# A change to a kernel

A Trainium2 kernel in Tile for eight cores. Each change is traced through the code before it is run; then its result is given, and at the end why.

## The inputs

From the reference program:

~~~python
kernel_name = 'mk_seq_postln_d1_jaxref_r8_41af75'
~~~

The reference program's inputs, by name, type and shape, before any split over the cores:

~~~text
L0_attn_hidden_states: bfloat16 [8, 512, 128]
L0_attn_W_in: bfloat16 [512, 128]
L0_attn_conv_w: bfloat16 [256, 4]
L0_attn_conv_b: bfloat16 [256]
L0_attn_log_dt: bfloat16 [256]
L0_attn_log_A_real: bfloat16 [256, 8]
L0_attn_A_imag: bfloat16 [256, 8]
L0_attn_C_re: bfloat16 [256, 8]
L0_attn_C_im: bfloat16 [256, 8]
L0_attn_D: bfloat16 [256]
L0_attn_W_out: bfloat16 [128, 256]
L0_ffn_gate_w: bfloat16 [8, 128]
L0_ffn_gate_b: bfloat16 [8]
L0_ffn_expert_bias: bfloat16 [8]
L0_ffn_w1: bfloat16 [8, 128, 512]
L0_ffn_b1: bfloat16 [8, 512]
L0_ffn_w2: bfloat16 [8, 512, 128]
L0_ffn_b2: bfloat16 [8, 128]
~~~

## The kernel

This version passes the check below.

~~~python
import ml_dtypes
import numpy as np
import concourse.bass as bass
import concourse.tile as tile
from concourse import mybir
from concourse.replica_groups import get_cc_xor_peer_info
BF = mybir.dt.bfloat16
F16 = mybir.dt.float16
F32 = mybir.dt.float32
AF = mybir.ActivationFunctionType
ALU = mybir.AluOpType
AX = mybir.AxisListType
ET = mybir.EngineType
GROUPS = [list(range(8))]
CORES = ("core_a", "core_b", "hbm")
MAGIC = 12582912.0
TWO_PI = 6.283185
ACT_EXPERTS = (0, 2)
BIAS_EXPERTS = (4, 6)
DVE_EXPERTS = (1, 3, 5, 7)
def input_shard_spec():
    spec = {"L0_attn_hidden_states": (CORES, None, None)}
    for n in ("log_dt", "D"):
        spec["L0_attn_" + n] = (CORES,)
    for n in ("log_A_real", "A_imag", "C_re", "C_im"):
        spec["L0_attn_" + n] = (CORES, None)
    return spec
def _tables():
    t = np.arange(512)
    p = np.arange(128)
    ph = 2 * np.pi * np.outer(t + 0.5, t + 0.5) / 1024
    fwd = np.stack([np.cos(ph), np.sin(ph)]).reshape(2, 4, 128, 512)
    fwd = fwd.transpose(2, 0, 1, 3).reshape(128, 8 * 512)
    ph = 2 * np.pi * np.outer(t + 0.5, t + 1.0) / 1024
    inv = np.stack([np.cos(ph), np.sin(ph)]).reshape(2, 4, 128, 512) / 512
    inv = inv.transpose(2, 0, 1, 3).reshape(128, 8 * 512)
    ident = np.eye(128)
    mask = (p[:, None] // 4 == np.arange(32)[None]).astype(float)
    upper = (p[:, None] < p[None]).astype(float)
    center = ident - 1.0 / 128
    e512 = np.tile(512.0 * np.arange(8) - 2048, (128, 4))
    small = np.concatenate([ident, mask, upper, center, e512], 1)
    tie = np.tile(-np.arange(8) * 2.0 ** -20, (128, 1))
    slot = 512.0 * np.arange(8)[None] - 2048 + p[:, None]
    f32c = np.concatenate([tie, slot], 1)
    bf = ml_dtypes.bfloat16
    return fwd.astype(bf), inv.astype(bf), small.astype(bf), f32c.astype(np.float32)
def kernel(tc, ins, outs):
    nc = tc.nc
    g = {k.split("_", 2)[2]: v for k, v in ins.items()}
    out = outs[0]
    fwd_np, inv_np, small_np, f32_np = _tables()
    fwd_d = nc.inline_tensor(fwd_np, name="dftmat")
    inv_d = nc.inline_tensor(inv_np, name="idftmat")
    small_d = nc.inline_tensor(small_np, name="smallc")
    f32_d = nc.inline_tensor(f32_np, name="f32c")
    mm = nc.tensor.matmul
    tr = nc.tensor.transpose
    act = nc.scalar.activation
    V, P = nc.vector, nc.gpsimd
    tt, ts, ptt, stt = V.tensor_tensor, V.tensor_scalar, P.tensor_tensor, V.scalar_tensor_tensor
    with (tc.sbuf_pool(name="cst", bufs=1) as cp, tc.sbuf_pool(name="wrk", bufs=2) as wp,
          tc.psum_pool(name="psa", bufs=5) as pa, tc.psum_pool(name="psb", bufs=3) as pb, tc.manual_schedule(engines={ET.PE, ET.DVE, ET.Activation, ET.SP})):
        def sb(shape, dt, name):
            return cp.tile(shape, dt, name=name)
        def ps(name, dt=F32, pool=pa):
            return pool.tile([128, 512 if dt == F32 else 1024], dt, tag="a" if pool is pa else "b", name=name)
        small = sb([128, 448], BF, "small")
        ident, mask = small[:, 0:128], small[:, 128:160]
        upper, center, e512 = small[:, 160:288], small[:, 288:416], small[0:1, 416:448]
        f32c = sb([128, 16], F32, "f32c")
        lp = sb([128, 3], BF, "lp")
        Ai = sb([128, 2], BF, "Ai")
        CC = sb([128, 2, 2], BF, "CC")
        drow = sb([1, 32], BF, "drow")
        x = sb([128, 4, 128], BF, "x")
        win = sb([128, 4, 128], BF, "win")
        cw = sb([128, 2, 4], BF, "cw")
        cb = sb([1, 256], BF, "cb")
        cs = sb([128, 8, 512], BF, "cs")
        ci = sb([128, 8, 512], BF, "ci")
        wout = sb([128, 256], BF, "wout")
        w1 = sb([128, 8, 512], BF, "w1")
        w2 = sb([128, 8, 4, 128], BF, "w2")
        b1 = sb([128, 8, 4], BF, "b1")
        b1r = sb([1, 4096], BF, "b1r")
        b2r = sb([1, 1024], BF, "b2r")
        gw = sb([8, 128], BF, "gw")
        gbr = sb([128, 16], BF, "gbr")
        it = sb([128, 28], F32, "it")
        iu = sb([128, 132], F32, "iu")
        slots = sb([128, 8, 128], F16, "slots")
        sdma, adma, pdma = nc.sync.dma_start, nc.scalar.dma_start, nc.gpsimd.dma_start
        def par_in(n):
            return g[n][:, :].rearrange("h (a b) -> (h a) b", b=2)
        sdma(out=lp[:, 0:1], in_=bass.AP(g["log_dt"], 0, [[1, 32], [0, 4], [1, 1]]))
        adma(out=lp[:, 1:3], in_=par_in("log_A_real"))
        P.iota(it[:, 0:16], pattern=[[1, 16]], base=-1, channel_multiplier=0, allow_small_or_imprecise_dtypes=True)
        P.iota(it[:, 16:24], pattern=[[16, 8]], base=0, channel_multiplier=0, allow_small_or_imprecise_dtypes=True)
        P.iota(it[:, 24:28], pattern=[[128, 4]], base=1, channel_multiplier=0, allow_small_or_imprecise_dtypes=True)
        P.iota(iu[:, 0:128], pattern=[[1, 128]], base=-1, channel_multiplier=0, allow_small_or_imprecise_dtypes=True)
        P.iota(iu[:, 128:132], pattern=[[128, 4]], base=1, channel_multiplier=0, allow_small_or_imprecise_dtypes=True)
        sdma(out=Ai[:], in_=par_in("A_imag"))
        sdma(out=small[:], in_=small_d[:, :])
        sdma(out=cw[:], in_=g["conv_w"][:, :].rearrange("(c p) j -> p c j", p=128))
        sdma(out=x[:], in_=g["hidden_states"][:, :, :].rearrange("o (p i) d -> p (o i) d", i=4))
        sdma(out=win[:], in_=g["W_in"][:, :].rearrange("(c p) d -> p c d", p=128))
        pdma(out=CC[:, 0], in_=par_in("C_re"))
        pdma(out=CC[:, 1], in_=par_in("C_im"))
        pdma(out=drow[:], in_=g["D"][:].unsqueeze(0))
        sdma(out=cb[:], in_=g["conv_b"][:].unsqueeze(0))
        sdma(out=wout[:], in_=g["W_out"][:, :])
        sdma(out=gw[:], in_=g["gate_w"][:, :])
        sdma(out=cs[:, 0:4], in_=fwd_d[:, 0:2048].rearrange("p (b f) -> p b f", b=4))
        sdma(out=cs[:, 4:8], in_=fwd_d[:, 2048:4096].rearrange("p (b f) -> p b f", b=4))
        sdma(out=gbr[:, 0:8], in_=bass.AP(g["gate_b"], 0, [[0, 128], [1, 8]]))
        sdma(out=gbr[:, 8:16], in_=bass.AP(g["expert_bias"], 0, [[0, 128], [1, 8]]))
        sdma(out=f32c[:], in_=f32_d[:, :])
        sdma(out=ci[:, 0:4], in_=inv_d[:, 0:2048].rearrange("p (b f) -> p b f", b=4))
        sdma(out=ci[:, 4:8], in_=inv_d[:, 2048:4096].rearrange("p (b f) -> p b f", b=4))
        sdma(out=b1[:], in_=g["b1"][:, :].rearrange("e (p c) -> p e c", c=4))
        sdma(out=b1r[:], in_=g["b1"][:, :].rearrange("e f -> (e f)").unsqueeze(0))
        sdma(out=b2r[:], in_=g["b2"][:, :].rearrange("e d -> (e d)").unsqueeze(0))
        dum = sb([128, 128], BF, "dum")
        V.memset(dum[:], 0.5)
        wrm = sb([128, 2], F32, "wrm")
        V.memset(wrm[:], 0.0)
        act(wrm[:, 0:1], wrm[:, 1:2], AF.Exp)
        wps = ps("wps")
        def warm(n):
            for _ in range(n):
                mm(wps[:], dum[:], dum[:].unsqueeze(1).to_broadcast([128, 4, 128]), start=True, stop=True)
        warm(9)
        ones = sb([1, 128], BF, "ones")
        V.memset(ones[:], 1.0)
        onesq = sb([128, 128], BF, "onesq")
        V.memset(onesq[:], 1.0)
        e0 = sb([1, 128], BF, "e0")
        V.memset(e0[:], 0.0)
        V.memset(e0[:, 0:1], 1.0)
        epsc = sb([128, 1], F32, "epsc")
        V.memset(epsc[:], 1e-5)
        hpi = sb([128, 1], F32, "hpi")
        V.memset(hpi[:], float(np.pi / 2) - 1e-6)
        xT = sb([128, 515], BF, "xT")
        V.memset(xT[:, 0:3], 0.0)
        dA = sb([128, 3], F32, "dA")
        rr = sb([128, 2], F32, "rr")
        tht = sb([128, 2], F32, "tht")
        Ef = sb([128, 2, 28], F32, "Ef")
        every = [sb([128, 7, 128], BF, "every%d" % i) for i in range(4)]
        E = sb([128, 2, 128], F32, "E")
        sn = sb([128, 2, 132], F32, "sn")
        co = sb([128, 2, 132], F32, "co")
        u = sb([128, 2, 132], F32, "u")
        ra = sb([128, 2, 132], F32, "ra")
        fr = sb([128, 2, 132], F32, "fr")
        fa = sb([128, 2, 132], F32, "fa")
        VV = sb([128, 2, 2, 128], BF, "VV")
        dt, Ae = dA[:, 0:1], dA[:, 1:3]
        act(dA[:], lp[:], AF.Exp)
        ts(rr[:], Ae, dt, -1.0, ALU.mult, ALU.mult)
        ts(tht[:], Ai[:], dt, float(1 / (2 * np.pi)), ALU.mult, ALU.mult)
        tt(u[:], iu[:].unsqueeze(1).to_broadcast([128, 2, 132]), tht[:].unsqueeze(2).to_broadcast([128, 2, 132]), ALU.mult)
        for j in range(2):
            act(Ef[:, j], it[:], AF.Exp, scale=rr[:, j:j + 1])
        act(wrm[:, 0:1], Ef[:, 1, 0:1], AF.Silu)
        ts(ra[:], u[:], MAGIC, MAGIC, ALU.add, ALU.subtract)
        tt(fr[:], u[:], ra[:], ALU.subtract)
        stt(fa[:], fr[:], -1.0, fr[:], ALU.mult, ALU.min)
        act(sn[:], fr[:], AF.Sin, scale=TWO_PI)
        act(co[:], fa[:], AF.Sin, scale=TWO_PI, bias=hpi[:])
        tt(E[:].rearrange("p j (a b) -> p j a b", b=16), Ef[:, :, 0:16].unsqueeze(2).to_broadcast([128, 2, 8, 16]),
           Ef[:, :, 16:24].unsqueeze(3).to_broadcast([128, 2, 8, 16]), ALU.mult)
        dg = sb([128, 2, 4, 128], BF, "dg")
        for c in range(2):
            ptt(dg[:, c], ident.unsqueeze(1).to_broadcast([128, 4, 128]),
                cw[:, c].unsqueeze(2).to_broadcast([128, 4, 128]), ALU.mult)
        xtp = ps("xtp", BF)
        for i in range(4):
            tr(xtp[:, 128 * i:128 * i + 128], x[:, i], ident)
        act(xT[:, 3:515].rearrange("d (p i) -> d i p", i=4), xtp[:, 0:512].rearrange("d (i p) -> d i p", i=4), AF.Copy)
        warm(2)
        wx = [sb([128, 4, 128], BF, "wx%d" % c) for c in range(2)]
        wzp = ps("wzp", BF)
        for c in range(2):
            tr(wzp[:, 128 * c:128 * c + 128], win[:, 2 + c], ident)
        for c in range(2):
            wp_ = ps("wxp", pool=pb)
            mm(wp_[:], win[:, c], dg[:, c], start=True, stop=True)
            act(wx[c][:], wp_[:].rearrange("p (j e) -> p j e", j=4), AF.Copy)
            if c == 0:
                warm(1)
        xp = [ps("xp0", pool=pb)]
        def conv_bias(c):
            mm(xp[c][:], ones[:], cb[:, 128 * c:128 * c + 128].unsqueeze(1).to_broadcast([1, 4, 128]), start=True, stop=False, skip_group_check=True)
        conv_bias(0)
        wz = sb([128, 256], BF, "wz")
        zs = sb([128, 2, 512], BF, "zs")
        gs = sb([128, 2, 2], F32, "gs")
        X1 = sb([128, 2, 2], F32, "X1")
        Y1 = sb([128, 2, 2], F32, "Y1")
        sm = sb([128, 10], F32, "sm")
        q = [sm[:, 2 * i:2 * i + 2] for i in range(5)]
        ptt(X1[:], CC[:], Ae.unsqueeze(1).to_broadcast([128, 2, 2]), ALU.mult)
        ptt(Y1[:], CC[:], Ai[:].unsqueeze(1).to_broadcast([128, 2, 2]), ALU.mult)
        ptt(q[3], Y1[:, 1], X1[:, 0], ALU.subtract)
        ptt(q[4], X1[:, 1], Y1[:, 0], ALU.add)
        Q = sb([128, 2, 2, 4], F32, "Q")
        p1 = sb([128, 2, 2], F32, "p1")
        p2 = sb([128, 2, 2], F32, "p2")
        F = sb([128, 2, 2], F32, "F")
        T1 = sb([128, 2, 2, 4], F32, "T1")
        T2 = sb([128, 2, 2, 4], F32, "T2")
        cf = sb([128, 2, 2, 4], F32, "cf")
        Bm = sb([128, 2, 2, 4, 32], BF, "Bm")
        tt(q[0], Ae, Ae, ALU.mult)
        tt(q[1], Ai[:], Ai[:], ALU.mult)
        tt(Q[:, 1], Ef[:, :, 24:28], sn[:, :, 128:132], ALU.mult)
        tt(q[2], q[0], q[1], ALU.add)
        tt(VV[:, 1], E[:], sn[:, :, 0:128], ALU.mult)
        V.tensor_copy(wz[:], wzp[:, 0:256])
        V.reciprocal(q[2], q[2])
        tt(Q[:, 0], Ef[:, :, 24:28], co[:, :, 128:132], ALU.mult)
        stt(gs[:, 0], q[3], 2.0, q[2], ALU.mult, ALU.mult)
        stt(gs[:, 1], q[4], -2.0, q[2], ALU.mult, ALU.mult)
        tt(VV[:, 0], E[:], co[:, :, 0:128], ALU.mult)
        e1 = Q[:, :, :, 0]
        stt(p1[:], e1[:, 0:1].to_broadcast([128, 2, 2]), -1.0, gs[:], ALU.add, ALU.mult)
        tt(p2[:], gs[:], e1[:, 1:2].to_broadcast([128, 2, 2]), ALU.mult)
        tt(F[:, 0], p1[:, 0], p2[:, 1], ALU.subtract)
        tt(F[:, 1], p1[:, 1], p2[:, 0], ALU.add)
        Fb = [F[:, a].unsqueeze(1).unsqueeze(3).to_broadcast([128, 2, 2, 4]) for a in range(2)]
        tt(T1[:], Q[:], Fb[0], ALU.mult)
        tt(T2[:], Q[:], Fb[1], ALU.mult)
        stt(cf[:, 1], T1[:, 1], -1.0, T2[:, 0], ALU.mult, ALU.subtract)
        tt(cf[:, 0], T1[:, 0], T2[:, 1], ALU.subtract)
        for a in (1, 0):
            (tt if a == 0 else ptt)(Bm[:, a].rearrange("p j i h -> p (j i) h"), mask.unsqueeze(1).to_broadcast([128, 8, 32]),
               cf[:, a].rearrange("p j i -> p (j i)").unsqueeze(2).to_broadcast([128, 8, 32]), ALU.mult)
        xs = sb([128, 2, 4, 128], BF, "xs")
        kt = sb([128, 128], BF, "kt")
        for c in range(2):
            zp = ps("zp")
            mm(zp[:], wz[:, 128 * c:128 * c + 128], xT[:, 3:515], start=True, stop=True)
            act(zs[:, c], zp[:], AF.Silu)
        def in_proj(c, blocks):
            for i in blocks:
                o = xp[c][:, 128 * i:128 * i + 128]
                for j in range(4):
                    mm(o, xT[:, 128 * i + j:128 * i + j + 128], wx[c][:, j], start=False, stop=j == 3, skip_group_check=True)
        in_proj(0, range(4))
        act(xs[:, 0], xp[0][:].rearrange("p (i e) -> p i e", i=4), AF.Silu)
        xp.append(ps("xp1", pool=pb))
        conv_bias(1)
        in_proj(1, (0,))
        wop = ps("wop", BF)
        kp = ps("kp")
        mm(kp[:, 0:32], e0[:], drow[:], start=True, stop=False, skip_group_check=True)
        for n, (a, j) in enumerate(((1, 0), (1, 1), (0, 0), (0, 1))):
            mm(kp[:, 0:128], VV[:, a, j], Bm[:, a, j].rearrange("p i h -> p (i h)"), start=False, stop=n == 3, skip_group_check=True)
        V.tensor_copy(kt[:], kp[:, 0:128])
        in_proj(1, (1, 2, 3))
        act(xs[:, 1], xp[1][:].rearrange("p (i e) -> p i e", i=4), AF.Silu)
        for i in range(3):
            V.memset(every[i][:], 0.0)
        kf = ps("kf")
        for b in range(8):
            fb = b % 4
            for i in range(4):
                mm(kf[:, 32 * b:32 * b + 32], cs[:, 4 * (b // 4) + i, 128 * fb:128 * fb + 128], kt[:, 32 * i:32 * i + 32],
                   start=i == 0, stop=i == 3)
        km = sb([128, 2, 4, 32], BF, "km")
        V.tensor_copy(km[:], kf[:, 0:256].rearrange("p (a b h) -> p a b h", a=2, b=4))
        kall = sb([128, 8, 256], BF, "kall")
        with tc.collective(replica_groups=GROUPS, shared_outs=[kall[:]], sems=1) as cc:
            (recv,) = cc.sems
            inc = cc.remote_dma_broadcast_einops(kall[:], km[:].rearrange("p a b h -> p (a b h)"), remote_sem=recv, repeat="R p f -> S p R f")
            cc.wait_inc(recv, inc, acquire=[kall[:]])
        for t in (w1[:, 0, 0:1], w2[:, 0, 0, 0:1], slots[:, 0, 0:1]):
            V.tensor_copy(t, km[:, 0, 0, 0:1])
        sdma(out=w1[:], in_=g["w1"][:, :, :].rearrange("e d f -> d e f"))
        sdma(out=w2[:], in_=g["w2"][:, :, :].rearrange("e (p c) d -> p e c d", c=4))
        P.iota(slots[:], pattern=[[512, 8], [1, 128]], base=-2048, channel_multiplier=0, allow_small_or_imprecise_dtypes=True)
        V.memset(every[3][:], 0.0)
        wog = sb([128, 2, 144], BF, "wog")
        idg = sb([128, 144], BF, "idg")
        gwT = sb([128, 8], BF, "gwT")
        for c in range(2):
            tr(wop[:, 128 * c:128 * c + 128], wout[:, 128 * c:128 * c + 128], ident)
        tr(wop[:, 256:264], gw[:], ident[0:8, 0:8])
        V.tensor_copy(gwT[:], wop[:, 256:264])
        V.tensor_copy(wog[:, :, 0:128], wop[:, 0:256].rearrange("p (c d) -> p c d", c=2))
        V.tensor_copy(idg[:, 0:128], ident)
        Xf = sb([128, 8, 2, 4, 32], BF, "Xf")
        def spectrum(c, a):
            xf = ps("xf", pool=pb)
            for fb in range(4):
                for i in range(4):
                    mm(xf[:, 128 * fb:128 * fb + 128], cs[:, 4 * a + i, 128 * fb:128 * fb + 128], xs[:, c, i], start=i == 0, stop=i == 3)
            o, v = Xf[:, 4 * c:4 * c + 4, a].rearrange("p r b h -> p b r h"), xf[:].rearrange("p (b r h) -> p b r h", b=4, r=4)
            if a == 1 and c == 0:
                V.tensor_copy(o, v)
            else:
                act(o, v, AF.Copy)
        spectrum(0, 0)
        g2 = ps("g2")
        mm(g2[:, 0:8], center, gwT[:], start=True, stop=True)
        V.tensor_copy(idg[:, 128:136], g2[:, 0:8])
        tt(idg[:, 136:144], g2[:, 0:8], idg[:, 128:136], ALU.subtract)
        gbs = sb([128, 8], F32, "gbs")
        tt(gbs[:], gbr[:, 0:8], gbr[:, 8:16], ALU.add)
        tt(gbs[:], gbs[:], f32c[:, 0:8], ALU.add)
        b1f = sb([128, 8, 4], F32, "b1f")
        V.tensor_copy(b1f[:], b1[:])
        nb1 = sb([128, 8, 4], BF, "nb1")
        ts(nb1[:], b1[:], -1.0, None, ALU.mult)
        idh = sb([128, 128], F16, "idh")
        V.tensor_copy(idh[:], ident)
        spectrum(0, 1)
        wg = ps("wg")
        for c in range(2):
            for h in range(2):
                mm(wg[:, 8 * c:8 * c + 8], wout[:, 128 * c:128 * c + 128], idg[:, 128 + 8 * h:136 + 8 * h], start=h == 0, stop=h == 1)
        spectrum(1, 0)
        spectrum(1, 1)
        act(wrm[:, 0:1], Xf[:, 7, 1, 0, 0:1], AF.Sqrt, scale=0.0)
        rp = [ps("rp%d" % h) for h in range(2)]
        def rblk(i, cols=slice(0, 144)):
            return rp[i // 2][:, 144 * (i % 2) + cols.start:144 * (i % 2) + cols.stop]
        Pf = sb([128, 2, 4, 8, 32], BF, "Pf")
        gt = sb([128, 2, 512], BF, "gt")
        kv = kall[:].rearrange("p r (a f) -> p r a f", a=2)
        xv = Xf[:].rearrange("p r a b h -> p r a (b h)")
        pv = Pf[:].rearrange("p a b r h -> p a r b h")
        yps = []
        for c in range(2):
            R = slice(4 * c, 4 * c + 4)
            XA, XB, Kr, Ki = xv[:, R, 0], xv[:, R, 1], kv[:, R, 0], kv[:, R, 1]
            m = wp.tile([128, 4, 4, 128], BF, name="m")
            mv4 = m[:].rearrange("p k r (b h) -> p k r b h", b=4)
            ptt(m[:, 3], XA, Ki, ALU.mult)
            tt(m[:, 0], XA, Kr, ALU.mult)
            tt(m[:, 1], XB, Ki, ALU.mult)
            tt(pv[:, 0, R], mv4[:, 0], mv4[:, 1], ALU.subtract)
            tt(m[:, 2], XB, Kr, ALU.mult)
            if c == 0:
                wgv = wg[:, 0:16].rearrange("p (c e) -> p c e", c=2)
            tt(pv[:, 1, R], mv4[:, 2], mv4[:, 3], ALU.add)
            yp = ps("yp", pool=pb)
            yps.append(yp)
            for a in range(2):
                for b in range(4):
                    mm(yp[:], Pf[:, a, b, R].rearrange("p r h -> p (r h)"), ci[:, 4 * a + b], start=a + b == 0, stop=a + b == 4)
        V.tensor_copy(wog[:, :, 128:136], wgv)
        tt(wog[:, :, 136:144], wgv, wog[:, :, 128:136], ALU.subtract)
        for c in range(2):
            tt(gt[:, c], yps[c][:], zs[:, c], ALU.mult)
            if c == 0:
                for i in range(4):
                    mm(rblk(i), xT[:, 3 + i:515:4], idg[:], start=i % 2 == 0, stop=False, skip_group_check=True)
            for i in range(4):
                mm(rblk(i), gt[:, c, i:512:4], wog[:, c], start=False, stop=c == 1, skip_group_check=True)
        def stats(src, n, name):
            st = sb([128, n, 6], F32, name + "st")
            mv = sb([128, n, 2], F32, name + "mv")
            sd = sb([128, n], F32, name + "sd")
            rs = sb([128, n], F32, name + "rs")
            for i in range(n):
                V.bn_stats(st[:, i], src(i))
            for i in range(n):
                V.bn_aggr(mv[:, i], st[:, i])
            act(sd[:], mv[:, :, 1], AF.Sqrt, bias=epsc[:])
            return mv, sd, rs
        mv, sd, rs = stats(lambda i: rblk(i, slice(0, 128)), 4, "ln1")
        la = sb([128, 4, 8], F32, "la")
        lb = sb([128, 4, 8], F32, "lb")
        mx = sb([128, 4], F32, "mx")
        oh = sb([128, 4, 8], BF, "oh")
        nmr = sb([128, 4], F32, "nmr")
        lg = [rp[h][:, 0:288].rearrange("p (i e) -> p i e", i=2) for h in range(2)]
        for h in range(2):
            V.tensor_copy(lb[:, 2 * h:2 * h + 2], lg[h][:, :, 128:136])
        for h in range(2):
            tt(lb[:, 2 * h:2 * h + 2], lb[:, 2 * h:2 * h + 2], lg[h][:, :, 136:144], ALU.add)
        V.reciprocal(rs[:], sd[:])
        tt(la[:], sd[:].unsqueeze(2).to_broadcast([128, 4, 8]), gbs[:].unsqueeze(1).to_broadcast([128, 4, 8]), ALU.mult)
        stt(nmr[:], mv[:, :, 0], -1.0, rs[:], ALU.mult, ALU.mult)
        tt(la[:], la[:], lb[:], ALU.add)
        V.tensor_reduce(mx[:], la[:], AX.X, ALU.max)
        tt(oh[:], la[:], mx[:].unsqueeze(2).to_broadcast([128, 4, 8]), ALU.is_equal)
        x1b = sb([128, 4, 128], BF, "x1b")
        for i in range(4):
            act(x1b[:, i], rblk(i, slice(0, 128)), AF.Identity, scale=rs[:, i:i + 1], bias=nmr[:, i:i + 1])
        cum = ps("cum")
        mm(cum[:, 0:32], ones[:], e512, start=True, stop=False, skip_group_check=True)
        hps = {}
        def prefill(e):
            hps[e] = ps("hp", pool=pb)
            if e in ACT_EXPERTS:
                for c in range(4):
                    mm(hps[e][:, 128 * c:128 * c + 128], b1r[:, 512 * e + c:512 * e + 512:4], ones[:], start=c == 0, stop=False, skip_group_check=True)
        for e in range(3):
            prefill(e)
        brow = sb([1, 1024], BF, "brow")
        bbs = []
        for h in range(2):
            bb = ps("bb")
            bbs.append(bb)
            mm(bb[0:1], ones[0:1, 0:1], b2r[:, 512 * h:512 * h + 512], start=True, stop=False, skip_group_check=True)
            for e in range(4 * h, 4 * h + 4):
                for c in range(4 if e in DVE_EXPERTS else 0):
                    mm(bb[0:1, 128 * (e % 4):128 * (e % 4) + 128], b1[:, e, c:c + 1], w2[:, e, c], start=False, stop=c == 3, skip_group_check=True)
            act(brow[:, 512 * h:512 * h + 512], bb[0:1], AF.Copy)
        mm(cum[:, 0:32], upper, oh[:].rearrange("p i e -> p (i e)"), start=False, stop=False, skip_group_check=True)
        for k in range(3):
            mm(cum[:, 8 * k + 8:32], onesq[:], oh[:, k:k + 1].to_broadcast([128, 3 - k, 8]), start=False, stop=k == 2, skip_group_check=True)
        ds_ = sb([128, 4, 8], F32, "ds")
        dst = sb([128, 4], F32, "dst")
        dsh = sb([128, 4], F16, "dsh")
        tt(ds_[:], cum[:, 0:32].rearrange("p (i e) -> p i e", i=4), oh[:], ALU.mult)
        V.tensor_reduce(dst[:], ds_[:], AX.X, ALU.add)
        Pm = sb([128, 4, 8, 128], BF, "Pm")
        xg = [ps("xg%d" % h) for h in range(2)]
        V.tensor_copy(dsh[:], dst[:])
        for i in range(4):
            for h in range(2 if i == 0 else 1):
                k = slice(4 * h, 4 * h + 4) if i == 0 else slice(0, 8)
                ts(Pm[:, i, k], slots[:, k], dst[:, i:i + 1], None, ALU.is_equal)
        db = ps("db")
        for k in range(4):
            mm(db[:, 128 * k:128 * k + 128], dsh[:, k:k + 1].to_broadcast([128, 128]), idh[:], start=True, stop=True)
        dB = sb([128, 512], F16, "dB")
        act(dB[:], db[:], AF.Copy)
        PT = sb([128, 8, 512], BF, "PT")
        def unperm(e):
            ts(PT[:, e], dB[:], f32c[:, 8 + e:9 + e], None, ALU.is_equal)
        for i in range(4):
            for h in range(2):
                mm(xg[h][:], x1b[:, i], Pm[:, i, 4 * h:4 * h + 4].rearrange("p e s -> p (e s)"), start=i == 0, stop=i == 3)
        for e in range(3):
            unperm(e)
        xsT = sb([128, 8, 128], BF, "xsT")
        for h in range(2):
            act(xsT[:, 4 * h:4 * h + 2], xg[h][:, 0:256].rearrange("p (e s) -> p e s", e=2), AF.Copy)
            V.tensor_copy(xsT[:, 4 * h + 2:4 * h + 4], xg[h][:, 256:512].rearrange("p (e s) -> p e s", e=2))
        y = sb([128, 8, 128], BF, "y")
        hTs = {}
        y2s = {}
        def up(e):
            hp = hps[e]
            pre = e in ACT_EXPERTS
            for c in range(4):
                mm(hp[:, 128 * c:128 * c + 128], w1[:, e, c:512:4], xsT[:, e], start=not pre, stop=True, skip_group_check=True)
            hT = hTs[e] = wp.tile([128, 4, 128], BF, name="hT", bufs=4)
            hv = hp[:].rearrange("p (c s) -> p c s", c=4)
            if pre:
                act(hT[:], hv, AF.Relu)
            elif e in BIAS_EXPERTS:
                for c in range(4):
                    act(hT[:, c], hv[:, c], AF.Relu, bias=b1f[:, e, c:c + 1])
            else:
                tt(hT[:], hv, nb1[:, e].unsqueeze(2).to_broadcast([128, 4, 128]), ALU.max)
            if e > 2:
                unperm(e)
        def down(e):
            y2 = y2s[e // 4]
            for c in range(4):
                mm(y2[:, 128 * (e % 4):128 * (e % 4) + 128], hTs[e][:, c], w2[:, e, c], start=False, stop=c == 3, skip_group_check=True)
            if e % 2:
                act(y[:, e - 1:e + 1], y2[:, 128 * (e % 4) - 128:128 * (e % 4) + 128].rearrange("p (e d) -> p e d", e=2), AF.Copy)
        def y_bias(h):
            y2s[h] = ps("y2")
            mm(y2s[h][:], ones[:], brow[:, 512 * h:512 * h + 512], start=True, stop=False, skip_group_check=True)
        r2s = []
        def r2b(i):
            return r2s[i // 2][:, 128 * (i % 2):128 * (i % 2) + 128]
        def unsort(i, es, last=False):
            for e in es:
                mm(r2b(i), PT[:, e, 128 * i:128 * i + 128], y[:, e], start=False, stop=last and e == es[-1], skip_group_check=True)
        def residual():
            r2s.append(ps("r2"))
            for i in (2 * len(r2s) - 2, 2 * len(r2s) - 1):
                mm(r2b(i), ident, x1b[:, i], start=i % 2 == 0, stop=False, skip_group_check=True)
        y_bias(0)
        residual()
        up(0)
        up(1)
        up(2)
        y_bias(1)
        residual()
        for e in range(5):
            down(e)
            prefill(e + 3)
            up(e + 3)
        down(5)
        for i in range(2):
            unsort(i, (0, 1, 2, 3))
        down(6)
        for i in range(2, 4):
            unsort(i, (0, 1, 2, 3))
        down(7)
        for i in range(4):
            unsort(i, (4, 5))
        for i in range(4):
            unsort(i, (6, 7), last=True)
        fin = [sb([128, 128], BF, "fin%d" % i) for i in range(4)]
        ov = out[:, :, :].rearrange("r (p i) d -> p r i d", i=4)
        mvs = [stats(lambda _: r2b(0), 1, "ln20")]
        for i in range(4):
            if i < 3:
                mvs.append(stats(lambda _: r2b(i + 1), 1, "ln2%d" % (i + 1)))
            mv2, sd2, rs2 = mvs[i]
            V.reciprocal(rs2[:], sd2[:])
            ts(fin[i][:], r2b(i), mv2[:, 0, 0:1], rs2[:], ALU.subtract, ALU.mult)
        with tc.collective(replica_groups=GROUPS, shared_outs=[t[:] for t in every], sems=4, stream="out") as cc:
            for arm in tc.SwitchCoreId([ET.Pool]):
                r = arm.logical % 8
                peers = [get_cc_xor_peer_info(arm.logical - r + k, k, node_id_4=arm.node_id_4) for k in range(1, 8)]
                if r:
                    to = peers[r - 1]
                    for i in range(4):
                        cc.remote_dma(every[i][:, r - 1], fin[i][:], remote_sem=cc.sems[i],
                                      pid=to.peer_pid, routing_id=to.peer_routing_id, dma_engine_mask=to.peer_dma_mask)
                else:
                    cc.wait_entry_barrier(synchronizes=[t[:] for t in every])
                    for i in range(4):
                        cc.wait_inc(cc.sems[i], sum(p.peer_dma_mask.bit_count() for p in peers), acquire=[every[i][:]])
        for n, i in ((0, 0), (0, 1), (1, 0), (0, 2), (1, 1), (0, 3), (1, 2), (1, 3)):
            if n:
                sdma(out=ov[:, 1:8, i], in_=every[i][:])
            else:
                sdma(out=ov[:, 0, i], in_=fin[i][:])
~~~

## The check

Each version is built for the chip and then run in the instruction-level simulator with its race detector on. The run must end, and the outputs must be finite and agree with the reference within bounds. A version can fail by a data race, a semaphore race, a deadlock, NaN or inf, wrong values, a read of memory that it has not written, or a refusal by the build. The simulator fills memory that was never written with NaN and refuses most reads of bytes that still belong to an earlier tile. Tile gives a tile its slot at its first write; tiles of one tag take their slots in the order in which the code first writes them, while other ready work may be reordered; a deadlock over slots is found when the kernel is built. The race detector takes semaphore waits and drains, with what follows from them, as order. Queue order serves between TensorE's matmuls and transposes, except in the row-tile case below; on another engine it does not order a compute instruction's write after an earlier compute instruction's read, whatever the distance. It also counts as data races, when nothing orders them, two engines on one PSUM bank and 32-partition quadrant, reads included; two matmuls from different row tiles of one tiling mode into one bank and quadrant; and two Pool instructions in which different Q7 cores both read or both write the same 16 partitions, the cores being counted from each operand's start partition. A wait on an engine's compute instruction covers its earlier compute instructions. Most reads of SBUF or PSUM bytes last written under another tensor's name are refused, padding included.

## Change 1, to the kernel above

~~~diff
--- before.py
+++ after.py
@@ -15,8 +15,8 @@
 CORES = ("core_a", "core_b", "hbm")
 MAGIC = 12582912.0
 TWO_PI = 6.283185
-ACT_EXPERTS = (0, 2)
-BIAS_EXPERTS = (4, 6)
+ACT_EXPERTS = (0, 2, 6)
+BIAS_EXPERTS = (4,)
 DVE_EXPERTS = (1, 3, 5, 7)
 def input_shard_spec():
     spec = {"L0_attn_hidden_states": (CORES, None, None)}
@@ -148,7 +148,6 @@
         rr = sb([128, 2], F32, "rr")
         tht = sb([128, 2], F32, "tht")
         Ef = sb([128, 2, 28], F32, "Ef")
-        every = [sb([128, 7, 128], BF, "every%d" % i) for i in range(4)]
         E = sb([128, 2, 128], F32, "E")
         sn = sb([128, 2, 132], F32, "sn")
         co = sb([128, 2, 132], F32, "co")
@@ -254,7 +253,7 @@
         xp.append(ps("xp1", pool=pb))
         conv_bias(1)
         in_proj(1, (0,))
-        wop = ps("wop", BF)
+        wop = ps("wop")
         kp = ps("kp")
         mm(kp[:, 0:32], e0[:], drow[:], start=True, stop=False, skip_group_check=True)
         for n, (a, j) in enumerate(((1, 0), (1, 1), (0, 0), (0, 1))):
@@ -262,8 +261,6 @@
         V.tensor_copy(kt[:], kp[:, 0:128])
         in_proj(1, (1, 2, 3))
         act(xs[:, 1], xp[1][:].rearrange("p (i e) -> p i e", i=4), AF.Silu)
-        for i in range(3):
-            V.memset(every[i][:], 0.0)
         kf = ps("kf")
         for b in range(8):
             fb = b % 4
@@ -282,16 +279,15 @@
         sdma(out=w1[:], in_=g["w1"][:, :, :].rearrange("e d f -> d e f"))
         sdma(out=w2[:], in_=g["w2"][:, :, :].rearrange("e (p c) d -> p e c d", c=4))
         P.iota(slots[:], pattern=[[512, 8], [1, 128]], base=-2048, channel_multiplier=0, allow_small_or_imprecise_dtypes=True)
-        V.memset(every[3][:], 0.0)
         wog = sb([128, 2, 144], BF, "wog")
         idg = sb([128, 144], BF, "idg")
         gwT = sb([128, 8], BF, "gwT")
         for c in range(2):
-            tr(wop[:, 128 * c:128 * c + 128], wout[:, 128 * c:128 * c + 128], ident)
-        tr(wop[:, 256:264], gw[:], ident[0:8, 0:8])
+            mm(wop[:, 128 * c:128 * c + 128], wout[:, 128 * c:128 * c + 128], center, start=True, stop=True)
+        mm(wop[:, 256:264], gw[:], ident[0:8, 0:8], start=True, stop=True)
         V.tensor_copy(gwT[:], wop[:, 256:264])
         V.tensor_copy(wog[:, :, 0:128], wop[:, 0:256].rearrange("p (c d) -> p c d", c=2))
-        V.tensor_copy(idg[:, 0:128], ident)
+        V.tensor_copy(idg[:, 0:128], center)
         Xf = sb([128, 8, 2, 4, 32], BF, "Xf")
         def spectrum(c, a):
             xf = ps("xf", pool=pb)
@@ -299,10 +295,7 @@
                 for i in range(4):
                     mm(xf[:, 128 * fb:128 * fb + 128], cs[:, 4 * a + i, 128 * fb:128 * fb + 128], xs[:, c, i], start=i == 0, stop=i == 3)
             o, v = Xf[:, 4 * c:4 * c + 4, a].rearrange("p r b h -> p b r h"), xf[:].rearrange("p (b r h) -> p b r h", b=4, r=4)
-            if a == 1 and c == 0:
-                V.tensor_copy(o, v)
-            else:
-                act(o, v, AF.Copy)
+            act(o, v, AF.Copy)
         spectrum(0, 0)
         g2 = ps("g2")
         mm(g2[:, 0:8], center, gwT[:], start=True, stop=True)
@@ -372,12 +365,21 @@
                 V.bn_aggr(mv[:, i], st[:, i])
             act(sd[:], mv[:, :, 1], AF.Sqrt, bias=epsc[:])
             return mv, sd, rs
-        mv, sd, rs = stats(lambda i: rblk(i, slice(0, 128)), 4, "ln1")
+        ssq = sb([128, 4], F32, "ssq")
+        junk = [sb([128, 128], F32, "junk%d" % i) for i in range(4)]
+        sd = sb([128, 4], F32, "sd")
+        rs = sb([128, 4], F32, "rs")
+        for i in range(4):
+            r = rblk(i, slice(0, 128))
+            if i < 2:
+                act(junk[i][:], r, AF.Square, accum_out=ssq[:, i:i + 1])
+            else:
+                stt(junk[i][:], r, 1.0, r, ALU.mult, ALU.mult, accum_out=ssq[:, i:i + 1])
+        act(sd[:], ssq[:], AF.Sqrt, bias=epsc[:], scale=1.0 / 128)
         la = sb([128, 4, 8], F32, "la")
         lb = sb([128, 4, 8], F32, "lb")
         mx = sb([128, 4], F32, "mx")
         oh = sb([128, 4, 8], BF, "oh")
-        nmr = sb([128, 4], F32, "nmr")
         lg = [rp[h][:, 0:288].rearrange("p (i e) -> p i e", i=2) for h in range(2)]
         for h in range(2):
             V.tensor_copy(lb[:, 2 * h:2 * h + 2], lg[h][:, :, 128:136])
@@ -385,13 +387,12 @@
             tt(lb[:, 2 * h:2 * h + 2], lb[:, 2 * h:2 * h + 2], lg[h][:, :, 136:144], ALU.add)
         V.reciprocal(rs[:], sd[:])
         tt(la[:], sd[:].unsqueeze(2).to_broadcast([128, 4, 8]), gbs[:].unsqueeze(1).to_broadcast([128, 4, 8]), ALU.mult)
-        stt(nmr[:], mv[:, :, 0], -1.0, rs[:], ALU.mult, ALU.mult)
         tt(la[:], la[:], lb[:], ALU.add)
         V.tensor_reduce(mx[:], la[:], AX.X, ALU.max)
         tt(oh[:], la[:], mx[:].unsqueeze(2).to_broadcast([128, 4, 8]), ALU.is_equal)
         x1b = sb([128, 4, 128], BF, "x1b")
         for i in range(4):
-            act(x1b[:, i], rblk(i, slice(0, 128)), AF.Identity, scale=rs[:, i:i + 1], bias=nmr[:, i:i + 1])
+            act(x1b[:, i], rblk(i, slice(0, 128)), AF.Copy, scale=rs[:, i:i + 1])
         cum = ps("cum")
         mm(cum[:, 0:32], ones[:], e512, start=True, stop=False, skip_group_check=True)
         hps = {}
@@ -400,21 +401,25 @@
             if e in ACT_EXPERTS:
                 for c in range(4):
                     mm(hps[e][:, 128 * c:128 * c + 128], b1r[:, 512 * e + c:512 * e + 512:4], ones[:], start=c == 0, stop=False, skip_group_check=True)
+        brow = sb([1, 1024], BF, "brow")
+        bbs = sb([1, 512], BF, "bbs")
+        bb = ps("bb")
+        for n, e in enumerate(DVE_EXPERTS):
+            for c in range(4):
+                mm(bb[0:1, 128 * n:128 * n + 128], b1[:, e, c:c + 1], w2[:, e, c], start=c == 0, stop=c == 3)
+        wps = ps("wps")
+        warm(2)
         for e in range(3):
             prefill(e)
-        brow = sb([1, 1024], BF, "brow")
-        bbs = []
-        for h in range(2):
-            bb = ps("bb")
-            bbs.append(bb)
-            mm(bb[0:1], ones[0:1, 0:1], b2r[:, 512 * h:512 * h + 512], start=True, stop=False, skip_group_check=True)
-            for e in range(4 * h, 4 * h + 4):
-                for c in range(4 if e in DVE_EXPERTS else 0):
-                    mm(bb[0:1, 128 * (e % 4):128 * (e % 4) + 128], b1[:, e, c:c + 1], w2[:, e, c], start=False, stop=c == 3, skip_group_check=True)
-            act(brow[:, 512 * h:512 * h + 512], bb[0:1], AF.Copy)
         mm(cum[:, 0:32], upper, oh[:].rearrange("p i e -> p (i e)"), start=False, stop=False, skip_group_check=True)
         for k in range(3):
             mm(cum[:, 8 * k + 8:32], onesq[:], oh[:, k:k + 1].to_broadcast([128, 3 - k, 8]), start=False, stop=k == 2, skip_group_check=True)
+        warm(2)
+        act(bbs[:], bb[0:1], AF.Copy)
+        b2v = b2r[:].rearrange("o (n k d) -> o n k d", k=2, d=128)
+        brv = brow[:].rearrange("o (n k d) -> o n k d", k=2, d=128)
+        P.tensor_copy(brv[:, :, 0], b2v[:, :, 0])
+        ptt(brv[:, :, 1], bbs[:].rearrange("o (n d) -> o n d", d=128), b2v[:, :, 1], ALU.add)
         ds_ = sb([128, 4, 8], F32, "ds")
         dst = sb([128, 4], F32, "dst")
         dsh = sb([128, 4], F16, "dsh")
@@ -497,37 +502,39 @@
         for i in range(2):
             unsort(i, (0, 1, 2, 3))
         down(6)
+        down(7)
         for i in range(2, 4):
             unsort(i, (0, 1, 2, 3))
-        down(7)
         for i in range(4):
             unsort(i, (4, 5))
         for i in range(4):
             unsort(i, (6, 7), last=True)
-        fin = [sb([128, 128], BF, "fin%d" % i) for i in range(4)]
+        fin = [sb([128, 2, 128], BF, "fin%d" % h) for h in range(2)]
+        every = [sb([128, 7, 256], BF, "every%d" % h) for h in range(2)]
+        nm2 = sb([128, 2], F32, "nm2")
         ov = out[:, :, :].rearrange("r (p i) d -> p r i d", i=4)
-        mvs = [stats(lambda _: r2b(0), 1, "ln20")]
-        for i in range(4):
-            if i < 3:
-                mvs.append(stats(lambda _: r2b(i + 1), 1, "ln2%d" % (i + 1)))
-            mv2, sd2, rs2 = mvs[i]
+        mvs = [stats(lambda i: r2b(i), 2, "ln20")]
+        for h in range(2):
+            if h == 0:
+                mvs.append(stats(lambda i: r2b(2 + i), 2, "ln21"))
+            mv2, sd2, rs2 = mvs[h]
             V.reciprocal(rs2[:], sd2[:])
-            ts(fin[i][:], r2b(i), mv2[:, 0, 0:1], rs2[:], ALU.subtract, ALU.mult)
-        with tc.collective(replica_groups=GROUPS, shared_outs=[t[:] for t in every], sems=4, stream="out") as cc:
-            for arm in tc.SwitchCoreId([ET.Pool]):
+            stt(nm2[:, h:h + 1], mv2[:, 1, 0:1], -1.0, rs2[:, 1:2], ALU.mult, ALU.mult)
+            ts(fin[h][:, 0], r2b(2 * h), mv2[:, 0, 0:1], rs2[:, 0:1], ALU.subtract, ALU.mult)
+            act(fin[h][:, 1], r2b(2 * h + 1), AF.Identity, scale=rs2[:, 1:2], bias=nm2[:, h:h + 1])
+        with tc.collective(replica_groups=GROUPS, shared_outs=[t[:] for t in every], sems=2, stream="out") as cc:
+            for arm in tc.SwitchCoreId([ET.Pool, ET.SP]):
                 r = arm.logical % 8
                 peers = [get_cc_xor_peer_info(arm.logical - r + k, k, node_id_4=arm.node_id_4) for k in range(1, 8)]
                 if r:
                     to = peers[r - 1]
-                    for i in range(4):
-                        cc.remote_dma(every[i][:, r - 1], fin[i][:], remote_sem=cc.sems[i],
+                    for h in range(2):
+                        cc.remote_dma(every[h][:, r - 1], fin[h][:].rearrange("p i d -> p (i d)"), remote_sem=cc.sems[h],
                                       pid=to.peer_pid, routing_id=to.peer_routing_id, dma_engine_mask=to.peer_dma_mask)
                 else:
                     cc.wait_entry_barrier(synchronizes=[t[:] for t in every])
-                    for i in range(4):
-                        cc.wait_inc(cc.sems[i], sum(p.peer_dma_mask.bit_count() for p in peers), acquire=[every[i][:]])
-        for n, i in ((0, 0), (0, 1), (1, 0), (0, 2), (1, 1), (0, 3), (1, 2), (1, 3)):
-            if n:
-                sdma(out=ov[:, 1:8, i], in_=every[i][:])
-            else:
-                sdma(out=ov[:, 0, i], in_=fin[i][:])
+                    for h in range(2):
+                        sdma(out=ov[:, 0, 2 * h:2 * h + 2], in_=fin[h][:])
+                    for h in range(2):
+                        cc.wait_inc(cc.sems[h], sum(p.peer_dma_mask.bit_count() for p in peers), acquire=[every[h][:]])
+                        sdma(out=ov[:, 1:8, 2 * h:2 * h + 2], in_=every[h][:].rearrange("p r (i d) -> p r i d", i=2))
~~~

### Trace

1. Hunks in order.
- `ACT_EXPERTS` gains 6 and `BIAS_EXPERTS` loses it: affects `prefill(6)`, `up(6)`, `hps[6]`.
- The four `every` tiles and their memsets go. Two tiles `[128, 7, 256]` appear near the end.
- `wop` becomes F32, its transposes become matmuls, with `center` as rhs for W_out. `idg[:, 0:128]` takes `center`.
- All `spectrum` evacuations move to ACT.
- LN1 `stats` becomes `ssq` by ACT Square (i = 0, 1) and DVE `stt` (i = 2, 3). `nmr` goes, and `x1b` uses Copy with scale.
- One `bb` bank replaces two, `bbs` is added, a second `wps` with `warm(2)` twice is added, and `brow` is built on Pool.
- `down(7)` moves ahead of two unsorts.
- `fin` and `every` are paired, the semaphores drop to 2, SP joins the switch, and output DMAs move into arm 0.

2. Expert 6. At e = 3 the loop calls `prefill(6)`, with c = 0 carrying `start=c == 0` and c = 1..3 without it. `b1r[:, 3072 + c:3584:4]` has 128 columns, ending within 4096. `up(6)` then has `pre` true, so its matmuls use `start=False` and add onto the bias; the evacuation is a Relu without bias. Expert 4 keeps its path. Each expert appears in exactly one tuple. Consistent.

3. `wop`. The lhsT is `wout[:, 128c:128c+128]` and the rhs is `center`, giving W_out-transposed times the centring matrix, [128, 128]. The diagonal 127/128 and the entry -1/128 are exact in bf16. `gw[:]` has K = 8, M = 128, with rhs `ident[0:8, 0:8]`, giving [128, 8] in columns 256:264. Three `start=True` matmuls share a bank, but each finishes its columns alone; the Trainium skill's PSUM page says `first_mm` clears bits, not data. All operands start at partition 0, so no two row positions meet. With `idg` also centred, `rblk` columns 0:128 hold the centred residual, and `g2` still uses `center` on raw `gwT`, so the logits keep their meaning.

4. LN1, DVE half. The lines are `r = rblk(i, slice(0, 128))`, then for i < 2 `act(junk[i][:], r, AF.Square, accum_out=ssq[:, i:i + 1])`, else `stt(junk[i][:], r, 1.0, r, ALU.mult, ALU.mult, accum_out=ssq[:, i:i + 1])`.
- `rblk(2)` is `rp[1][:, 0:128]` and `rblk(3)` is `rp[1][:, 144:272]`.
- `rp` comes from `ps("rp%d" % h)`, so `pa`, PSUM.
- i = 0 and 1: ACT reads one PSUM tensor, which is legal.
- i = 2: in0 is PSUM `r`, the scalar is an immediate, in1 is the same PSUM `r`.
- i = 3: the same.

Is a second tensor input from PSUM allowed on VectorE? The PSUM page says a VectorE instruction may take at most one; given two, trn2 reads the second as zeros and reports no error. The exempt cases are pointer scalars and the match pairs, and neither applies here. Equality of the two access patterns is no listed exemption.

The surrounding code keeps to the rule: `lb` is first copied from `lg[h][:, :, 128:136]`, and only then added to `lg[h][:, :, 136:144]`. `wgv` is subtracted against SBUF `wog`, `yps[c]` is multiplied by SBUF `zs`. The two new instructions break it, on every core and every schedule.

5. Consequence, if the build were to let it through and the simulator to follow the chip. The product is r times 0, so `ssq[:, 2:4]` is 0 and `sd` for those columns is sqrt(1e-5), about 0.00316. `rs` is then about 316, `x1b[:, 2:4]` is hugely over-scaled, and `gbs` is weighted by 0.003 in `la`, which can also change the routing. The result would be finite but wrong. Whether the builder rejects the operand pair is not in the printed lines; it is an operand pair the hardware rules forbid.

6. Banks in LN1. ACT reads `rp[0]` while DVE copies logits from it later; Tile orders two engines on one bank within a tensor. `x1b` Copy with `scale=rs[:, i:i + 1]` takes a [128, 1] pointer, legal on ScalarE.

7. `pa` slots. After `wg` is evacuated into `wog`, the live tiles are `rp0`, `rp1`, `cum`, `bb`, new `wps`: five of five. The next first write is `db`, which needs a release. `rp0` and `rp1` end with the four `x1b` activations, which wait only on `rs` and precede `act(bbs...)`. `db` waits on `dsh`, from `cum`. No PE instruction before `db` needs a sixth slot. `warm` reads the rebound `wps`, which is only written. No cycle.

8. `bb` and `brow`. For n = 0..3, e = 1, 3, 5, 7 fill columns 0, 128, 256, 384 of partition 0, each group finished before the next `start`. ACT copies all 512 to `bbs` in SBUF, so Pool never touches PSUM. `b2v[:, :, 1]` with k = 1 is expert 2n + 1, matching n. `brv[:, :, 0]` and `[:, :, 1]` cover all eight experts before `y_bias(0)`. Both Pool writes start at partition 0, so the same core does both. The extra bf16 rounding is small.

9. LN2. The `r2` bank h is read by DVE for i = 2h and ACT for i = 2h + 1; same tensor, so Tile serializes. `nm2` is -mean times rs of column 1, written before the ACT read. Both halves of `fin[h]` are written before the sends.

10. `every` without memsets. Each tile has its own name in a `bufs=1` pool, so no earlier tile owned the bytes. Peers r = 1..7 write slots 0..6 of both halves, and arm 0 reads all seven after `wait_inc(... acquire=[every[h][:]])`. `kall` likewise is only a `shared_outs` target before its reads. Other cores no longer read `every`; their old rows 1:8 were zeros, so only core 0's output can have been compared. How the collective allocates in the two-engine switch is not printed.

11. Weighing. The riskiest remaining place is step 10, uncertain but plausible. Step 4 is certain in the code: two PSUM tensor inputs in one VectorE instruction, twice. It would be met first at the build, as an operand the hardware does not allow. Should the build accept it, wrong values come next. Forecast: refusal by the build.

Verdict before the run: the build refuses it (chance of passing: 23 in 100).

### Result

The version was refused by the build.

~~~text
AssertionError: scalar_tensor_tensor: in0 and in1 cannot both be in PSUM; an instruction reads at most one non-scalar input from PSUM (copy one to SBUF first)
~~~

## Trying a fix

Step 4 found it: in the `stt` for i = 2 and 3, the message's `in0` and `in1` are both `r`, a slice of PSUM tile `rp[1]`. One must come from SBUF; copying `r` into `junk[i]` first supplies it and keeps the ACT and DVE split.

~~~diff
--- before.py
+++ after.py
@@ -375,5 +375,6 @@
                 act(junk[i][:], r, AF.Square, accum_out=ssq[:, i:i + 1])
             else:
-                stt(junk[i][:], r, 1.0, r, ALU.mult, ALU.mult, accum_out=ssq[:, i:i + 1])
+                V.tensor_copy(junk[i][:], r)
+                stt(junk[i][:], junk[i][:], 1.0, r, ALU.mult, ALU.mult, accum_out=ssq[:, i:i + 1])
         act(sd[:], ssq[:], AF.Sqrt, bias=epsc[:], scale=1.0 / 128)
         la = sb([128, 4, 8], F32, "la")
~~~

Each `stt` now reads one PSUM tensor and one SBUF tensor of equal F32 values, so the refusal should go. Output and `in0` share the same pattern, as the `lb` add already does, and no tile or slot is added. The remaining risks are that `accum_out` does not sum, and a fault in the new switch: DMAs inside arm 0 or `every` without memsets, which the refusal could have hidden. Passing is somewhat likelier than not. Chance of passing: 64 in 100.

The patched version passed the check.

The run confirms that the copy into `junk[i]` removes the refusal, and that `accum_out` sums closely enough for the outputs to agree; the patched version was not run on a chip. The patch cures the fault for the check and keeps the ACT and DVE split, at the price of one more VectorE instruction for each of i = 2 and 3. Squaring those two blocks on ACT as well would also avoid the pair, but would give up the split.

## Why change 1 failed

The rule is in the message and on the Trainium skill's PSUM page: a VectorE instruction takes at most one tensor input from PSUM, and using the same slice twice is no listed exception. Before the change, `V.bn_stats(st[:, i], src(i))` took the PSUM slice as its only tensor input, so these lines kept to the rule.

On a chip. The build refuses this version, so no program exists and nothing reaches a chip.

The trace in hindsight. Step 4 decided it: it followed `r` to `rp` in the PSUM pool and counted two tensor inputs. The refusal settles the doubt left open in step 5, whether the builder rejects the pair; its wrong-value branch is never reached.

Step 10, which step 11 called the riskiest remaining place, holds where it says of `every` that "no earlier tile owned the bytes": each tile has a name of its own in a `bufs=1` pool. It says itself that the allocation in the two-engine switch is not printed; the patched version keeps those lines and passed.

Step 7's slot count (`rp0`, `rp1`, `cum`, `bb`, `wps`, five of `bufs=5`) recounts correctly, and the patched version, which keeps these lines, passed.

To carry over. When a VectorE instruction takes two tensor inputs, such as a sum of squares that replaces a statistics call on matmul output, check the memory of both: one PSUM slice passed as in0 and in1 counts as two PSUM inputs.
